# A change to a kernel

A Trainium2 kernel in raw Bass. Each change is traced through the code before it is run; then its result is given, and at the end why.

## The inputs

From the reference program:

~~~python
kernel_name = 'mk_seq_preln_d1_jaxref_r4_e9ffb5'
~~~

The reference program's inputs, by name, type and shape:

~~~text
L0_attn_x: float32 [2, 2048, 256]
L0_attn_Wq: float32 [256, 256]
L0_attn_bq: float32 [256]
L0_attn_Wk: float32 [256, 256]
L0_attn_bk: float32 [256]
L0_attn_Wv: float32 [256, 256]
L0_attn_bv: float32 [256]
L0_attn_Wo: float32 [256, 256]
L0_attn_bo: float32 [256]
L0_attn_decay_params: float32 [16, 2]
L0_attn_mix_weights: float32 [16, 2]
L0_ffn_W1: float32 [1024, 256]
L0_ffn_b1: float32 [1024]
L0_ffn_W2: float32 [256, 1024]
L0_ffn_b2: float32 [256]
~~~

## The kernel

This version passes the check below. Parts that the changes do not touch are left out, as marked.

~~~python
from contextlib import ExitStack
import concourse.bass as bass
from concourse import mybir
F32 = mybir.dt.float32
F16 = mybir.dt.float16
ALU = mybir.AluOpType
ACT = mybir.ActivationFunctionType
AX = mybir.AxisListType
P = 128
BATCH, SEQ, EMBED = 2, 2048, 256
HEADS, HEAD_DIM, DECAYS = 16, 16, 2
FF = 4 * EMBED
EC = EMBED // P
FC = FF // P
BLOCKS = SEQ // P
PAIRS = HEADS // 2
STEPS = BATCH * PAIRS
# ... lines 18 to 22 left out
RAW = len(LEVELS)
# ... lines 24 to 31 left out
QUADS = 16
# ... lines 33 to 35 left out
def normalize(nc, dve, x, out, stats, mv, rstd, spare, step, sqrt_in, sqrt_out, sqrt_count, last,
# ... lines 37 to 39 left out
    step(ins)
# ... lines 41 to 43 left out
    step(ins)
# ... lines 45 to 48 left out
    step(nc.vector.reciprocal(rstd[:], rstd[:]))
# ... lines 50 to 52 left out
def for_groups(eng, body):
    with eng.Fori(0, GROUPS // 2 - 1) as i:
# ... lines 55 to 58 left out
class PairBuilder:
    CHUNKS = 2 * (RAW + 1)
    def __init__(self, nc, scr, sb, sem):
# ... lines 62 to 67 left out
        self.qk_in = sem("qk_in")
        self.decayed_ready, self.hi_ready, self.lo_ready = sem("decayed_ready"), sem("hi_ready"), sem("lo_ready")
    LOADS = 6
    def load(self, sp, pair):
        half = P // 2
        q_rows = self.scr["q"].rearrange("n b m (h r) t -> (b m h) r n t", r=ROWS)[pair]
        sp.dma_start(self.qk[0:half], q_rows).then_inc(self.qk_in, QUADS)
        k_rows = self.scr["k"].rearrange("b m (h r) t -> (b m h) r t", r=ROWS)[pair]
        sp.dma_start(self.qk[half:P], k_rows.unsqueeze(1).broadcast_to([ROWS, DECAYS, SEQ])
                     ).then_inc(self.qk_in, QUADS)
        factors = self.scr["table"].rearrange("(h s) n x -> h s n x", s=2)[pair % PAIRS]
        for k in range(2):
            for s in range(2):
                first = k * half + s * ROWS
                sp.dma_start(self.table[first:first + ROWS],
                             factors[s].unsqueeze(0).broadcast_to([HEAD_DIM, DECAYS, 2 * HALF])
                             ).then_inc(self.qk_in, QUADS)
    def loaded(self, builds):
        return self.LOADS * QUADS * (builds + 1)
# ... lines 87 to 106 left out
    def cast(self, act, c, builds):
        level, side = self.at(c)
        if level < RAW:
            act.wait_ge(self.decayed_ready, (self.CHUNKS - 2) * builds + c - 1)
        self.nc.scalar.copy(self.half_view(self.hi[:, level], level, side), self.source(c)).then_inc(self.hi_ready, 1)
    def rest(self, eng, ops, c, builds):
        level, side = self.at(c)
        eng.wait_ge(self.hi_ready, self.CHUNKS * builds + c + 1)
        ops.tensor_tensor(self.half_view(self.lo[:, level], level, side), self.source(c),
                                     self.half_view(self.hi[:, level], level, side), ALU.subtract).then_inc(self.lo_ready, 1)
def token_block(nc, a, keep, builder, scr):
    ident, wot = keep["ident"], keep["wot"]
    with ExitStack() as ctx:
        def sb(name, shape, dt=F32):
            return ctx.enter_context(nc.sbuf_tensor(name, shape, dt))
        def sem(name):
            return ctx.enter_context(nc.semaphore(name))
# ... lines 124 to 182 left out
        def _(sp):
            def load_x(g, u):
                sp.dma_start(x[:, u], x_groups[g]).then_inc(x_loaded[u], QUADS)
            def store(b, at, kb, g, u, x_after=True, first_pair=False):
# ... lines 187 to 192 left out
                if first_pair:
                    builder.load(sp, 0)
# ... lines 195 to 213 left out
            with sp.Fori(0, HALF_GROUPS // 2) as i:
# ... lines 215 to 227 left out
        def _(pool):
# ... lines 229 to 245 left out
            while n < HALF:
                top = min(n, HALF - 1 - n)
                if top > 0:
                    ins = nc.gpsimd.tensor_tensor(power[:, :, n + 1:n + 1 + top], power[:, :, 1:1 + top],
# ... lines 250 to 253 left out
                ins = nc.gpsimd.tensor_tensor(power[:, :, 2 * HALF - 2 * n:2 * HALF - n], down,
# ... lines 255 to 265 left out
            for at, n, first in sides:
                nc.gpsimd.tensor_tensor(hat_part[:, at:at + n], power[:, 0, first:first + n],
                                        mix_h[:, 0:1].broadcast_to([HEADS, n]), ALU.mult)
                ins = nc.gpsimd.tensor_tensor(hat[:, at:at + n], power[:, 1, first:first + n],
# ... lines 270 to 284 left out
            pool.wait_ge(builder.qk_in, builder.loaded(0))
            for c in range(2, builder.CHUNKS):
                if c >= 4:
                    pool.wait_ge(builder.lo_ready, c - 1)
                builder.multiply(c)
        @block.vector
        def _(dve):
# ... lines 292 to 301 left out
            def x_hat_of(g, u, meanwhile=None):
                taken = [0]
                def step(ins):
                    taken[0] += 1
                    ins.then_inc(dve_step, 1)
                    dve.wait_ge(dve_step, DVE_STEPS * g + taken[0])
                dve.wait_ge(x_loaded[u], QUADS * (g // 2 + 1))
                normalize(nc, dve, x[:, u], x[:, u], stats, mv, rstd, spare, step, sqrt_in, sqrt_out, g + 1,
# ... lines 310 to 353 left out
            def body(g, u, more, rests=()):
# ... lines 355 to 362 left out
                if more >= 1:
                    x_t_of(g + 1, 1 - u)
                if more >= 2:
# ... lines 366 to 370 left out
                for c in rests:
                    builder.rest(dve, nc.vector, c, 0)
            with dve.Fori(0, HALF_GROUPS // 2) as i:
# ... lines 374 to 380 left out
        def _(act):
# ... lines 382 to 416 left out
            def body(g, u, more, casts=()):
                if more >= 1:
                    x_t_of(g + 1, 1 - u)
                if more >= 2:
                    root(g + 2)
                for c in casts:
                    if c == 0:
                        act.wait_ge(builder.qk_in, builder.loaded(0))
                    builder.cast(act, c, 0)
# ... lines 426 to 432 left out
            with act.Fori(0, HALF_GROUPS // 2) as i:
# ... lines 434 to 439 left out
            for c in (8, 9):
                builder.cast(act, c, 0)
            act.wait_ge(later_in, 3 * QUADS)
        @block.tensor
        def _(pe):
# ... lines 445 to 453 left out
                for ec in range(EC):
                    for fc in range(EC):
                        last = nc.tensor.transpose(qk_bank[:, m, (ec * EC + fc) * P:(ec * EC + fc + 1) * P],
                                                   wn[:, m, fc, ec * P:(ec + 1) * P], ident[:])
                last.then_inc(w_turned, 1)
            pe.sem_inc(turned, 1)
            pe.sem_inc(qk_done, 8)
            pe.wait_ge(ident_done, 1)
            turn_x(0, 0)
            pe.wait_ge(w_in, 4 * QUADS)
            for m in (2, 1, 0, 3):
                turn_w(m)
            pe.wait_ge(sums_ready, 2)
            nc.tensor.matmul(v_bank[:, 0, 0:2], ones[:], abs_sum[:], start=True, stop=True).then_inc(total_ready, 1)
            pe.wait_ge(w_taken, 4)
            pe.wait_ge(w_lo_ready, 3)
            pe.wait_ge(cuts_ready, 1)
            def body(g, u, more):
                pe.wait_ge(xt_dve, g + 2)
                pe.wait_ge(xt_act, g + 2)
                pe.wait_ge(v_taken, 2 * g + 2)
                parts = [(c, x_part, w_part) for c in range(EC)
                         for x_part, w_part in ((xt_hi, w_hi), (xt_lo, w_hi), (xt_hi, w_lo))]
                for t in range(TILES):
                    for j, (c, x_part, w_part) in enumerate(parts):
                        last = nc.tensor.matmul(v_bank[:, t // 2, (t % 2) * EMBED:(t % 2 + 1) * EMBED],
                                                x_part[:, u, c, t * P:(t + 1) * P], w_part[:, 2, c],
                                                start=(j == 0), stop=(j == len(parts) - 1), skip_group_check=True)
                    if t % 2:
                        last.then_inc(v_done, 1)
                if more >= 1:
                    turn_x(g + 1, 1 - u)
                for k, (w, m) in enumerate(((1, 0), (1, 1), (0, 0), (0, 1))):
                    if k == 0:
                        pe.wait_ge(k_taken, 2 * g + 2)
                    if k == 2:
                        pe.wait_ge(q_taken, 2 * g + 2)
                    for j, (c, x_part, w_part) in enumerate(parts):
                        last = nc.tensor.matmul(qk_bank[:, k], w_part[:, w, c, m * P:(m + 1) * P], x_part[:, u, c],
                                                start=(j == 0), stop=(j == len(parts) - 1))
                    last.then_inc(qk_done, 1)
            for_groups(pe, body)
SLOTS = BLOCKS * 2
UNIT_SLOTS = BLOCKS // 2
UNITS = 4
LEAD = UNIT_SLOTS + 4
RING = 3
ITEMS = 4
RED_SLOT, TURN_SLOT = 4, 5
RING_STEP = ITEMS * SLOTS + UNITS
AHEAD_ITEMS = ITEMS * LEAD + 1
EXPS = 2 * SLOTS
def ring_item(slot, k):
    turns = sum(1 for s in range(min(slot, 0), max(slot, 0)) if s % UNIT_SLOTS == TURN_SLOT and s >= 1 - UNIT_SLOTS)
    return ITEMS * slot + k + (turns if slot > 0 else -turns)
def score_parts(block, side):
    at = block * P
    parts = []
    for level, hs in enumerate(LEVELS):
        mate = (at // hs) ^ 1
        for col in range(mate * hs, (mate + 1) * hs, min(hs, 512)):
            parts.append((level, col, min(hs, 512)))
    parts.append((RAW, at, P))
    return [p for p in parts if side is None or p[1] // HALF == side]
def attention_block(nc, keep, builder, scr):
    ident = keep["ident"]
    with ExitStack() as ctx:
        def sb(name, shape, dt=F32):
            return ctx.enter_context(nc.sbuf_tensor(name, shape, dt))
        def sem(name):
            return ctx.enter_context(nc.semaphore(name))
        q_stack = [sb(f"q_stack{h}", [STACK + MAXROWS, 2, RAW + 1, HALF], F16) for h in range(2)]
        k_stack = [sb(f"k_stack{h}", [STACK + MAXROWS, RAW + 1, SEQ], F16) for h in range(2)]
        probs = sb("probs", [P, 4, HALF])
        diag = [sb(f"diag{h}", [P, BLOCKS, P]) for h in range(2)]
        mask = [sb(f"mask{h}", [P, P]) for h in range(2)]
        v_ones = [sb(f"v_ones{h}", [P, BLOCKS, ROWS]) for h in range(2)]
        part_max = sb("part_max", [P, 2, UNIT_SLOTS, 5])
        row_max = sb("row_max", [P, 2, UNIT_SLOTS])
        max_repeated = sb("max_repeated", [P, MAXROWS * RAW, UNIT_SLOTS])
        max_rows = sb("max_rows", [MAXROWS * RAW * UNIT_SLOTS, P], F16)
        scrap = sb("scrap", [UNIT_SLOTS, 1])
        unit = sb("unit", [P, 1])
        warm = sb("warm", [P, 1])
        heads_out = sb("heads_out", [P, 2, 512])
        tile = [ctx.enter_context(nc.psum_tensor(f"tile{t}", [P, 2, 512], F32)) for t in range(2)]
        ring = ctx.enter_context(nc.psum_tensor("ring", [P, RING, 512], F32))
        acc = ctx.enter_context(nc.psum_tensor("acc", [P, 512], F32))
        tile_full = sem("tile_full")
        exp_done = sem("exp_done")
        probs_used = sem("probs_used")
        ring_full = sem("ring_full")
        ring_free = sem("ring_free")
        acc_full, acc_free = sem("acc_full"), sem("acc_free")
        out_stored = [sem(f"out_stored{h}") for h in range(2)]
        blocks_seen = sem("blocks_seen")
        max_ready, max_seen = sem("max_ready"), sem("max_seen")
        repeated_ready = sem("repeated_ready")
        rows_ready, rows_in = sem("rows_ready"), sem("rows_in")
        diag_ready = sem("diag_ready")
        stack_free = [sem(f"stack_free{h}") for h in range(2)]
        raw_in = [sem(f"raw_in{h}") for h in range(2)]
        k_in = [[sem(f"k_in{h}_{x}") for x in range(2)] for h in range(2)]
        q_in = [[sem(f"q_in{h}_{x}") for x in range(2)] for h in range(2)]
        mask_in = [sem(f"mask_in{h}") for h in range(2)]
        v_in = [sem(f"v_in{h}") for h in range(2)]
        qk_in, lo_ready = builder.qk_in, builder.lo_ready
        unit_ready, const_ready = sem("unit_ready"), sem("const_ready")
        LO_ROWS = RAW * UNIT_SLOTS
        CHUNKS = builder.CHUNKS
        PART_DMAS = 3
        block = ctx.enter_context(nc.Block())
        masks = bass.AP(scr["hat"].tensor, P - 1, [[4 * P * P, PAIRS], [2 * P * P, 2], [2 * P - 1, P], [1, P]])
        order = [("rest", 0), ("rest", 1), ("product", 2)]
        for c in range(3, CHUNKS):
            order += [("product", c), ("rest", c - 1)]
        order.append(("rest", CHUNKS - 1))
        pool_steps = (order[:5], order[5:14], order[14:], [])
        hi_slot = (0, 1, 4, 5, 7, 8, 10, 12, 14, 15)
        @block.sync
        def _(sp):
            def load_part(h, k, done, level, count, first, columns):
                row = (2 * k + h) * ROWS
                hi, lo = builder.hi, builder.lo
                for j, part in enumerate((hi, lo, hi) if k else (hi, hi, lo)):
                    src = part[row:row + ROWS, level:level + count, first:first + columns]
                    if k:
                        dst = k_stack[h][j * ROWS:(j + 1) * ROWS, level:level + count, first:first + columns]
                    elif columns == HALF:
                        dst = q_stack[h][j * ROWS:(j + 1) * ROWS, first // HALF, level:level + count]
                    else:
                        dst = q_stack[h][j * ROWS:(j + 1) * ROWS, :, level]
                    sp.dma_start(dst, src).then_inc(done, QUADS)
            def load_raw(h, builds):
                sp.wait_ge(lo_ready, CHUNKS * (builds - 1) + 2)
                for k in range(2):
                    load_part(h, k, raw_in[h], RAW, 1, 0, SEQ)
            def load_q(h, half):
                load_part(h, 0, q_in[h][half], 0, RAW, half * HALF, HALF)
            def load_k(h, levels=(0, 1)):
                for x in levels:
                    load_part(h, 1, k_in[h][x], 2 * x, 2, 0, SEQ)
            def load_v(h, pair):
                sp.dma_start(v_ones[h][:], scr["v"].rearrange("b (h s) p k c -> (b h) s p k c", s=2)[pair, h]
                             ).then_inc(v_in[h], QUADS)
            def load_mask(h, pair):
                sp.dma_start(mask[h][:], masks[pair % PAIRS, h]
                             ).then_inc(mask_in[h], QUADS)
            def store_max_rows(h, half, count):
                sp.wait_ge(rows_ready, count)
                sp.dma_start(q_stack[h][STACK:STACK + MAXROWS, half, 0:RAW],
                             max_rows[:]).then_inc(rows_in, QUADS)
            def store_out(i, u):
                sp.wait_ge(acc_free, UNITS * i + u + 2)
                h, half = u // 2, u % 2
                row = (i // PAIRS) * HEADS + i * 2 + (half * HEADS + h)
                sp.dma_start(scr["out"].rearrange("b f h r t -> (b f h) r t")[row], heads_out[:, u % 2]
                             ).then_inc(out_stored[u % 2], QUADS)
            load_q(0, 0)
            load_k(0)
            load_mask(0, 0)
            load_raw(0, 1)
            load_mask(1, 0)
            load_q(0, 1)
            load_v(0, 0)
            load_raw(1, 1)
# ... lines 620 to 666 stand in the diff
                for h in range(2):
                    for done in (q_in[h][0], q_in[h][1], k_in[h][level // 2]):
                        pool.wait_ge(done, PART_DMAS * QUADS * builds)
            def free(c, builds):
                level, side = builder.at(c)
                if side == 0 and level != 3:
                    level_free(level, builds)
                if c == 2:
                    pool.wait_ge(qk_in, builder.loaded(builds))
                pool.wait_ge(lo_ready, CHUNKS * builds + max(c - 1, 2))
            def diag_minus_max(h, half, count):
                pool.wait_ge(max_ready, count)
                part = diag[h][:, half * UNIT_SLOTS:(half + 1) * UNIT_SLOTS]
                nc.gpsimd.tensor_tensor(part, part, row_max[:, half].unsqueeze(2).broadcast_to([P, UNIT_SLOTS, P]),
# ... lines 681 to 687 stand in the diff
                            free(c, i + 1)
                            builder.multiply(c)
# ... lines 690 to 695 stand in the diff
                if c == 0:
                    act.wait_ge(qk_in, builder.loaded(builds))
                    for h in range(2):
                        act.wait_ge(raw_in[h], 2 * PART_DMAS * QUADS * builds)
                builder.cast(act, c, builds)
            act.sem_inc(acc_free, 1)
            for h in range(2):
                act.sem_inc(out_stored[h], QUADS)
            act.wait_ge(unit_ready, 1)
            for h in range(2):
                rows = k_stack[h][STACK:STACK + MAXROWS, 0:RAW].rearrange("p l x -> p (l x)")
                nc.scalar.copy(rows, unit[STACK:STACK + MAXROWS].broadcast_to([MAXROWS, RAW * SEQ])
                               ).then_inc(const_ready, 1)
            def repeat_max(par, count):
                act.wait_ge(max_ready, count)
                nc.scalar.copy(max_repeated[:], row_max[:, par].unsqueeze(1).broadcast_to([P, MAXROWS * RAW, UNIT_SLOTS])
                               ).then_inc(repeated_ready, 1)
# ... lines 713 to 719 stand in the diff
                    nc.scalar.copy(heads_out[:, u % 2], acc[:]).then_inc(acc_free, 1)
# ... lines 721 to 728 stand in the diff
                                             scale=1.0 / (SCALE * SCALE * HEAD_DIM ** 0.5)).then_inc(exp_done, 1)
# ... lines 730 to 741 stand in the diff
                return ring[:, n % RING]
            def max_block(slot, b, i):
                h, q = b // BLOCKS % 2, b % BLOCKS
                out = part_max[:, b // UNIT_SLOTS % 2, b % UNIT_SLOTS]
                for k in range(ITEMS):
                    n = ring_item(slot, k)
                    if q == 0 and k == ITEMS - 1:
                        dve.wait_ge(mask_in[h], QUADS * (i + 1 + b // SLOTS))
                    dve.wait_ge(ring_full, n + AHEAD_ITEMS + 1)
                    if k < ITEMS - 1:
                        nc.vector.tensor_reduce(out[:, k:k + 1], ring_bank(n), AX.X, ALU.max).then_inc(ring_free, 1)
                        continue
                    nc.vector.tensor_reduce(out[:, 3:4], ring_bank(n)[:, 0:3 * P], AX.X,
                                            ALU.max).then_inc(blocks_seen, 1)
                    nc.vector.tensor_tensor_reduce(out=diag[h][:, q], in0=ring_bank(n)[:, 3 * P:4 * P], in1=mask[h][:],
                                                   scale=1.0, scalar=-3.0e38, op0=ALU.mult, op1=ALU.max,
                                                   accum_out=out[:, 4:5]).then_inc(ring_free, 1)
            def finish_max(par, seen, count):
                dve.wait_ge(blocks_seen, seen)
                if count is not None:
                    dve.wait_ge(diag_ready, count)
                nc.vector.tensor_reduce(row_max[:, par], part_max[:, par], AX.X, ALU.max).then_inc(max_ready, 1)
            def split_max(slot, unit_count):
                n = ring_item(slot, ITEMS)
                dve.wait_ge(ring_full, n + AHEAD_ITEMS + 1)
                if unit_count is not None:
                    dve.wait_ge(rows_in, QUADS * unit_count)
                src = ring_bank(n)[0:MAXROWS * LO_ROWS, 0:P]
                nc.vector.tensor_scalar(max_rows[:], src, -1.0 / MAXUNIT, None, ALU.mult).then_inc(max_seen, 1)
                dve.wait_ge(max_seen, (unit_count if unit_count is not None else 0) + 1)
                nc.vector.scalar_tensor_tensor(out=max_rows[LO_ROWS:], in0=src[LO_ROWS:], scalar=-1.0 / MAXUNIT,
                                               in1=max_rows[LO_ROWS:], op0=ALU.mult,
                                               op1=ALU.subtract).then_inc(rows_ready, 1)
                nc.vector.tensor_copy(scrap[:], src[0:UNIT_SLOTS, 0:1]).then_inc(ring_free, 1)
            nc.vector.memset(unit[:], MAXUNIT).then_inc(unit_ready, 1)
            for s in range(-LEAD, 0):
                max_block(s, s + LEAD, 0)
                if s % UNIT_SLOTS == RED_SLOT and s + LEAD >= UNIT_SLOTS:
# ... lines 780 to 795 stand in the diff
                h, q = b // BLOCKS % 2, b % BLOCKS
                q0 = q * P % HALF
                parts = score_parts(q, None)
                banks = [[parts[0]], [parts[1]], [parts[2]], parts[3:]]
                for k in ks:
                    n = ring_item(slot, k)
                    if n + AHEAD_ITEMS - RING + 1 > 0:
                        pe.wait_ge(ring_free, n + AHEAD_ITEMS - RING + 1)
                    need = {(0, 0): (k_in[h][0], q_in[h][0]), (0, 3): (k_in[h][1],),
                            (UNIT_SLOTS, 0): (q_in[h][1],)}.get((q, k), ())
                    for done in need:
                        pe.wait_ge(done, PART_DMAS * QUADS * (i + 1 + b // SLOTS))
                    if (q, k) == (0, 3):
                        pe.wait_ge(raw_in[h], 2 * PART_DMAS * QUADS * (i + 1 + b // SLOTS))
                    col = 0
                    for j, (level, first, width) in enumerate(banks[k]):
                        last = nc.tensor.matmul(ring[:, n % RING, col:col + width],
                                                q_stack[h][0:STACK, q // UNIT_SLOTS, level, q0:q0 + P],
                                                k_stack[h][0:STACK, level, first:first + width],
                                                start=(j == 0), stop=True, skip_group_check=True)
                        col += width
                    last.then_inc(ring_full, 1)
            def turn_max(slot, count):
                n = ring_item(slot, ITEMS)
                pe.wait_ge(ring_free, n + AHEAD_ITEMS - RING + 1)
                pe.wait_ge(repeated_ready, count)
                nc.tensor.transpose(ring[0:MAXROWS * LO_ROWS, n % RING, 0:P],
                                    max_repeated[:].rearrange("p r b -> p (r b)"), ident[:]).then_inc(ring_full, 1)
            def scores(t):
                u, kb = t // BLOCKS, t % BLOCKS
                h, half = u // 2, u % 2
                pe.wait_ge(exp_done, t + 1)
                started = set()
                for level, first, width in score_parts(kb, half):
                    col = first - half * HALF
                    bank, at = col // 512, col % 512
                    out = tile[t % 2][:, bank, at:at + width]
                    if level == RAW:
                        last = nc.tensor.matmul(out, diag[h][:, kb], ident[:], is_transpose=True,
                                                start=bank not in started, stop=True, skip_group_check=True)
                    else:
                        last = nc.tensor.matmul(out, k_stack[h][:, level, kb * P:(kb + 1) * P],
                                                q_stack[h][:, half, level, col:col + width],
                                                start=bank not in started, stop=True, skip_group_check=True)
                    started.add(bank)
                last.then_inc(tile_full, 1)
            def products(j):
                u = j // UNIT_SLOTS
                h = u // 2
                for par in range(2):
                    t = 2 * j + par
                    pe.wait_ge(exp_done, t + 3)
                    for qt in range(2):
                        row = (2 * par + qt) * ROWS
                        last = nc.tensor.matmul(acc[row:row + ROWS], v_ones[h][:, t % BLOCKS],
                                                probs[:, t % 4, qt * 512:(qt + 1) * 512],
                                                start=(j % UNIT_SLOTS == 0), stop=(j % UNIT_SLOTS == UNIT_SLOTS - 1),
                                                skip_group_check=True)
                        if j % (2 * UNIT_SLOTS) == 2 * UNIT_SLOTS - 1 and (par, qt) == (0, 0):
                            last.then_inc(stack_free[h], 1)
                        if j % UNIT_SLOTS == UNIT_SLOTS - 1 and (par, qt) == (0, 1):
                            last.then_inc(probs_used, 1)
                last.then_inc(acc_full if j % UNIT_SLOTS == UNIT_SLOTS - 1 else probs_used, 1)
            pe.sem_inc(probs_used, 2)
            pe.sem_inc(stack_free[1], 1)
            for s in range(-LEAD, 0):
                max_scores(s, s + LEAD, range(ITEMS), 0)
# ... lines 863 to 880 stand in the diff
                            pe.wait_ge(acc_free, UNITS * i + j // UNIT_SLOTS + 1)
# ... lines 882 to 892 stand in the diff
    with ExitStack() as ctx:
        def sb(name, shape, dt=F32):
            return ctx.enter_context(nc.sbuf_tensor(name, shape, dt))
        def sem(name):
            return ctx.enter_context(nc.semaphore(name))
        w1t = sb("w1t", [P, EC, FF], F16)
        w2t = sb("w2t", [P, FC, EMBED], F16)
        sums_in = sb("sums_in", [P, 2, EC, 2, GROUP])
        p_sums_in = sb("p_sums_in", [P, 2, 2, PART])
        p_sums = sb("p_sums", [P, PART])
        inv = sb("inv", [P, PART])
        inv_all = sb("inv_all", [P, 2, EC, GROUP])
        x_in = sb("x_res", [P, 2, TILES, EMBED])
        sums = sb("sums", [P, EC, GROUP])
        heads = sb("heads", [P, EC, GROUP])
        x_bias = sb("x_bias", [P, TILES, EMBED])
        y = sb("y", [P, TILES, EMBED])
        y_bias = sb("y_bias", [P, 2, TILES, EMBED])
        z = sb("z", [P, TILES, EMBED])
        z_hi = sb("z_hi", [P, EC, GROUP], F16)
        z_lo = sb("z_lo", [P, EC, GROUP], F16)
        hidden = sb("hidden", [P, FC, GROUP])
        h_hi = sb("h_hi", [P, FC, GROUP], F16)
        h_lo = sb("h_lo", [P, FC, GROUP], F16)
        result = sb("result", [P, 2, TILES, EMBED])
        stats = sb("stats2", [P, TILES, 6])
        mv = sb("mv2", [P, TILES, 2])
        rstd = sb("rstd2", [P, TILES])
        spare = sb("spare2", [P, 1])
        up = ctx.enter_context(nc.psum_tensor("up", [P, 2, GROUP], F32))
        attn = ctx.enter_context(nc.psum_tensor("attn", [P, TILES, EMBED], F32))
        turn = ctx.enter_context(nc.psum_tensor("turn2", [P, EC, GROUP], F32))
        down = ctx.enter_context(nc.psum_tensor("down", [P, TILES, EMBED], F32))
        loaded = [sem(f"loaded{u}") for u in range(2)]
        stored = [sem(f"out_done{u}") for u in range(2)]
        heads_ready, x_bias_ready, attn_done, y_ready, y_bias_ready = (
            sem("heads_ready"), sem("x_bias_ready"), sem("attn_done"), sem("y_ready"), sem("y_bias_ready"))
        sqrt_in, sqrt_out, z_ready, turned = sem("sqrt_in2"), sem("sqrt_out2"), sem("z_ready"), sem("turned2")
        z_hi_ready, z_lo_ready = sem("z_hi_ready"), sem("z_lo_ready")
        up_done, up_taken, h_hi_ready, h_lo_ready = sem("up_done"), sem("up_taken"), sem("h_hi_ready"), sem("h_lo_ready")
        down_done, result_ready, dve_step = sem("down_done"), sem("result_ready"), sem("dve_step2")
        w_turned, w_taken = sem("ffn_w_turned"), sem("ffn_w_taken")
        p_sums_loaded = [sem(f"p_sums_loaded{u}") for u in range(2)]
        p_sums_added, inv_ready, inv_stored = sem("p_sums_added"), sem("inv_ready"), sem("inv_stored")
        inv_in = [sem(f"inv_in{u}") for u in range(2)]
        W_BANKS = 4
        LOADS = 2 * EC + 1
        TURN_AT = 6
        DVE_STEPS = 4
        LOOPED = GROUPS - 2
        block = ctx.enter_context(nc.Block())
        x_groups = a["x"].rearrange("b s e -> (b s) e").rearrange("(g t p) e -> g p t e", t=TILES, p=P)
        out_groups = out.rearrange("b s e -> (b s) e").rearrange("(g t p) e -> g p t e", t=TILES, p=P)
# ... lines 946 to 951 left out
        def _(sp):
# ... lines 953 to 956 left out
            def load(pair, u):
                for c in range(EC):
                    for r in range(2):
                        sp.dma_start(sums_in[:, u, c, r], out_scr[pair, u, c, r]).then_inc(loaded[u], QUADS)
                sp.dma_start(x_in[:, u], x_groups[pair * 2 + u]).then_inc(loaded[u], QUADS)
# ... lines 962 to 970 left out
            def body(pair, u, load_next=True):
                g = pair * 2 + u
                if load_next:
# ... lines 974 to 976 left out
                    load(pair + 1, u)
# ... lines 978 to 986 left out
            load(0, 0)
            spread_inverse(0, 0)
            store_inverse(1)
            load(0, 1)
            spread_inverse(1, 1)
            with sp.Fori(0, LOOPED // 2) as i:
# ... lines 993 to 999 left out
        def _(pool):
            def add_out_bias(g, u):
                pool.wait_ge(loaded[u], LOADS * QUADS * (g // 2 + 1))
                nc.gpsimd.tensor_tensor(x_bias[:], x_in[:, u], lead(keep["bo_all"][:], TILES), ALU.add
                                        ).then_inc(x_bias_ready, 1)
            def add_ffn_bias(g, u, seen):
                pool.wait_ge(y_ready, g + 1)
                pool.wait_ge(result_ready, seen)
                nc.gpsimd.tensor_tensor(y_bias[:, u], y[:], lead(keep["b2_all"][:], TILES), ALU.add
                                        ).then_inc(y_bias_ready, 1)
            def body(g, u, more):
                if more:
# ... lines 1012 to 1015 left out
                if more:
# ... lines 1017 to 1021 left out
        def _(act):
# ... lines 1023 to 1028 left out
            def body(g, u, more):
# ... lines 1030 to 1033 left out
                if more:
# ... lines 1035 to 1046 left out
        def _(dve):
            def divide(g, u):
                dve.wait_ge(inv_in[u], EC * QUADS * (g // 2 + 1))
                dve.wait_ge(loaded[u], LOADS * QUADS * (g // 2 + 1))
# ... lines 1051 to 1060 left out
            def residual(g, first=False):
# ... lines 1062 to 1068 left out
                def step(ins):
                    taken[0] += 1
                    ins.then_inc(dve_step, 1)
                    dve.wait_ge(dve_step, DVE_STEPS * g + taken[0])
                normalize(nc, dve, y, z, stats, mv, rstd, spare, step, sqrt_in, sqrt_out, g + 1,
# ... lines 1074 to 1077 left out
            def body(g, u, more):
                if more:
# ... lines 1080 to 1083 left out
                if more:
                    residual(g + 1)
                if more == 2:
                    invert(g + 2, u, True)
                if more:
# ... lines 1089 to 1101 left out
        def _(pe):
# ... lines 1103 to 1119 left out
            def body(g, u, more):
# ... lines 1121 to 1130 left out
                if more:
                    attn_product(g + 1)
                pe.wait_ge(result_ready, g + 1)
                for f in range(FC):
                    if more and f == TURN_AT:
# ... lines 1136 to 1166 left out
def build(nc, a, out):
    scr = {
# ... lines 1169 to 1171 left out
        "v": nc.dram_tensor("v_scratch", [BATCH, HEADS, P, BLOCKS, ROWS], F32).ap(),
# ... lines 1173 to 1176 left out
    with ExitStack() as ctx:
        def sb(name, shape, dt=F32):
            return ctx.enter_context(nc.sbuf_tensor(name, shape, dt))
# ... lines 1180 to 1183 left out
        with ExitStack() as scores:
            builder = PairBuilder(nc, scr, lambda name, shape, dt=F32: scores.enter_context(nc.sbuf_tensor(name, shape, dt)),
                                  lambda name: scores.enter_context(nc.semaphore(name)))
            token_block(nc, a, keep, builder, scr)
            attention_block(nc, keep, builder, scr)
# ... lines 1189 to 1203 left out
~~~

## The check

Each version is built for the chip and then run in the instruction-level simulator with its race detector on. The run must end, and the outputs must be finite and agree with the reference within bounds. A version can fail by a data race, a semaphore race, a deadlock, NaN or inf, wrong values, a read of memory that it has not written, or a refusal by the build. The simulator fills memory that was never written with NaN and refuses most reads of bytes that still belong to an earlier tile.

## Change 1, to the kernel above

~~~diff
--- before.py
+++ after.py
@@ -620,47 +620,53 @@
             load_q(1, 0)
             builder.load(sp, 1)
             store_max_rows(0, 0, 1)
-            with sp.Fori(0, STEPS) as i:
+            def step(i, more):
                 sp.wait_ge(stack_free[1], i + 1)
                 load_k(1)
                 load_q(1, 1)
                 sp.wait_ge(acc_free, UNITS * i + 1)
                 load_v(1, i)
                 store_max_rows(0, 1, UNITS * i + 2)
-                sp.wait_ge(blocks_seen, SLOTS * i + BLOCKS + 1)
-                load_mask(0, (i + 1) % STEPS)
-                load_raw(0, i + 2)
+                if more:
+                    sp.wait_ge(blocks_seen, SLOTS * i + BLOCKS + 1)
+                    load_mask(0, i + 1)
+                    load_raw(0, i + 2)
                 store_out(i, 0)
                 store_max_rows(1, 0, UNITS * i + 3)
-                sp.wait_ge(lo_ready, CHUNKS * (i + 1) + 6)
-                sp.wait_ge(stack_free[0], i + 1)
-                load_k(0, levels=(0,))
-                sp.wait_ge(lo_ready, CHUNKS * (i + 2))
-                load_q(0, 0)
-                load_k(0, levels=(1,))
-                load_q(0, 1)
+                if more:
+                    sp.wait_ge(lo_ready, CHUNKS * (i + 1) + 6)
+                    sp.wait_ge(stack_free[0], i + 1)
+                    load_k(0, levels=(0,))
+                    sp.wait_ge(lo_ready, CHUNKS * (i + 2))
+                    load_q(0, 0)
+                    load_k(0, levels=(1,))
+                    load_q(0, 1)
                 store_out(i, 1)
-                load_v(0, (i + 1) % STEPS)
+                if more:
+                    load_v(0, i + 1)
                 store_max_rows(1, 1, UNITS * i + 4)
-                builder.load(sp, (i + 2) % STEPS)
-                sp.wait_ge(blocks_seen, SLOTS * i + 2 * BLOCKS + 1)
-                load_mask(1, (i + 1) % STEPS)
-                load_raw(1, i + 2)
+                if more:
+                    builder.load(sp, (i + 2) % STEPS)
+                    sp.wait_ge(blocks_seen, SLOTS * i + 2 * BLOCKS + 1)
+                    load_mask(1, i + 1)
+                    load_raw(1, i + 2)
                 store_out(i, 2)
-                load_q(1, 0)
-                store_max_rows(0, 0, UNITS * i + 5)
+                if more:
+                    load_q(1, 0)
+                    store_max_rows(0, 0, UNITS * i + 5)
                 store_out(i, 3)
+            with sp.Fori(0, STEPS - 1) as i:
+                step(i, True)
+            step(STEPS - 1, False)
             for h in range(2):
                 sp.wait_ge(out_stored[h], (2 * STEPS + 1) * QUADS)
-                sp.wait_ge(mask_in[h], QUADS * (STEPS + 1))
-                sp.wait_ge(raw_in[h], 2 * PART_DMAS * QUADS * (STEPS + 1))
-                sp.wait_ge(q_in[h][0], PART_DMAS * QUADS * (STEPS + 1))
-                for done in (q_in[h][1], k_in[h][0], k_in[h][1]):
-                    sp.wait_ge(done, PART_DMAS * QUADS * (STEPS + 1 - h))
-            sp.wait_ge(v_in[0], QUADS * (STEPS + 1))
-            sp.wait_ge(v_in[1], QUADS * STEPS)
-            sp.wait_ge(qk_in, builder.loaded(STEPS + 1))
-            sp.wait_ge(rows_in, QUADS * (UNITS * STEPS + 1))
+                sp.wait_ge(mask_in[h], QUADS * STEPS)
+                sp.wait_ge(raw_in[h], 2 * PART_DMAS * QUADS * STEPS)
+                for done in (*q_in[h], *k_in[h]):
+                    sp.wait_ge(done, PART_DMAS * QUADS * STEPS)
+                sp.wait_ge(v_in[h], QUADS * STEPS)
+            sp.wait_ge(qk_in, builder.loaded(STEPS))
+            sp.wait_ge(rows_in, QUADS * UNITS * STEPS)
         @block.gpsimd
         def _(pool):
             def level_free(level, builds):
@@ -681,7 +687,7 @@
                                         ALU.subtract).then_inc(diag_ready, 1)
             pool.sem_inc(diag_ready, 1)
             diag_minus_max(0, 0, 1)
-            with pool.Fori(0, STEPS) as i:
+            with pool.Fori(0, STEPS - 1) as i:
                 for u in range(1, UNITS + 1):
                     for step, c in pool_steps[u - 1]:
                         if step == "product":
@@ -690,6 +696,8 @@
                         else:
                             builder.rest(pool, nc.gpsimd, c, i + 1)
                     diag_minus_max((u // 2) % 2, u % 2, UNITS * i + u + 1)
+            for u in range(1, UNITS):
+                diag_minus_max((u // 2) % 2, u % 2, UNITS * (STEPS - 1) + u + 1)
         @block.scalar
         def _(act):
             def cast(c, builds):
@@ -713,7 +721,7 @@
             nc.scalar.activation(warm[:], ident[:, 0:1], ACT.Exp)
             repeat_max(0, 1)
             act.sem_inc(exp_done, 2)
-            with act.Fori(0, STEPS) as i:
+            def step(i, more):
                 def take_unit(u):
                     act.wait_ge(acc_full, UNITS * i + u + 1)
                     act.wait_ge(out_stored[u % 2], QUADS * (2 * i + u // 2 + 1))
@@ -721,8 +729,8 @@
                 for s in range(SLOTS):
                     act.wait_ge(probs_used, s + 1)
                     for t in (2 * s, 2 * s + 1):
-                        if s % UNIT_SLOTS == TURN_SLOT and t % 2:
-                            u = s // UNIT_SLOTS + 1
+                        u = s // UNIT_SLOTS + 1
+                        if s % UNIT_SLOTS == TURN_SLOT and t % 2 and (more or u < UNITS):
                             repeat_max(u % 2, UNITS * i + u + 1)
                         act.wait_ge(tile_full, t + 1)
                         nc.scalar.activation(probs[:, t % 4], tile[t % 2][:].rearrange("p a b -> p (a b)"), ACT.Exp,
@@ -730,12 +738,15 @@
                     if s % UNIT_SLOTS == 0 and s > 0:
                         take_unit(s // UNIT_SLOTS - 1)
                     for c in range(CHUNKS):
-                        if hi_slot[c] == s:
+                        if more and hi_slot[c] == s:
                             cast(c, i + 1)
                 take_unit(UNITS - 1)
+            with act.Fori(0, STEPS - 1) as i:
+                step(i, True)
                 act.drain()
                 act.sem_inc(probs_used, -SLOTS)
                 act.sem_inc(tile_full, -EXPS)
+            step(STEPS - 1, False)
         @block.vector
         def _(dve):
             def ring_bank(n):
@@ -780,16 +791,26 @@
                     finish_max(0, s + LEAD + 1, None)
                 if s % UNIT_SLOTS == TURN_SLOT and s + LEAD >= UNIT_SLOTS:
                     split_max(s, None)
-            with dve.Fori(0, STEPS) as i:
+            def step(i, more):
                 for s in range(SLOTS):
-                    max_block(s, s + LEAD, i)
+                    if more or s + LEAD < SLOTS:
+                        max_block(s, s + LEAD, i)
                     u = s // UNIT_SLOTS + 1
+                    if not more and u == UNITS:
+                        continue
                     if s % UNIT_SLOTS == RED_SLOT:
-                        finish_max(u % 2, SLOTS * i + s + LEAD + 1, UNITS * i + u)
+                        seen = SLOTS * i + s + LEAD + 1
+                        if not more and s + LEAD >= SLOTS:
+                            dve.wait_ge(ring_free, ring_item(SLOTS - LEAD - 1, ITEMS - 1) + AHEAD_ITEMS + 1)
+                            seen = SLOTS * STEPS
+                        finish_max(u % 2, seen, UNITS * i + u)
                     if s % UNIT_SLOTS == TURN_SLOT:
                         split_max(s, UNITS * i + u)
+            with dve.Fori(0, STEPS - 1) as i:
+                step(i, True)
                 dve.drain()
                 dve.sem_inc(ring_full, -RING_STEP)
+            step(STEPS - 1, False)
         @block.tensor
         def _(pe):
             def max_scores(slot, b, ks, i):
@@ -863,18 +884,21 @@
                 if s % UNIT_SLOTS == TURN_SLOT and s + LEAD >= UNIT_SLOTS:
                     turn_max(s, 1)
             pe.wait_ge(const_ready, 2)
-            with pe.Fori(0, STEPS) as i:
+            def step(i, more):
                 for s in range(SLOTS):
+                    ahead = more or s + LEAD < SLOTS
                     if s % UNIT_SLOTS == 0:
                         u = s // UNIT_SLOTS
                         pe.wait_ge(rows_in, QUADS * (UNITS * i + u + 1))
                         pe.wait_ge(diag_ready, UNITS * i + u + 2)
                     scores(2 * s)
-                    max_scores(s, s + LEAD, (0, 1), i)
+                    if ahead:
+                        max_scores(s, s + LEAD, (0, 1), i)
                     scores(2 * s + 1)
                     if s == SLOTS - 1:
                         products(s - 1)
-                    max_scores(s, s + LEAD, (2, 3), i)
+                    if ahead:
+                        max_scores(s, s + LEAD, (2, 3), i)
                     j = s if s == SLOTS - 1 else s - 1
                     if j >= 0:
                         if j % UNIT_SLOTS == 0:
@@ -882,11 +906,14 @@
                         if j % (2 * UNIT_SLOTS) == 0:
                             pe.wait_ge(v_in[j // (2 * UNIT_SLOTS)], QUADS * (i + 1))
                         products(j)
-                    if s % UNIT_SLOTS == TURN_SLOT:
+                    if s % UNIT_SLOTS == TURN_SLOT and (more or s + UNIT_SLOTS < SLOTS):
                         turn_max(s, UNITS * i + s // UNIT_SLOTS + 2)
+            with pe.Fori(0, STEPS - 1) as i:
+                step(i, True)
                 pe.drain()
                 pe.sem_inc(exp_done, -EXPS)
                 pe.sem_inc(ring_free, -RING_STEP)
+            step(STEPS - 1, False)
 def ffn_block(nc, a, keep, scr, out):
     ident, wot, ternary = keep["ident"], keep["wot"], keep["ternary"]
     PART = HEADS * GROUP // P
~~~

### Trace

1. Hunks, in order.
- sync: loop cut to STEPS-1 = 15 trips plus a peeled `step(15, False)`. The next-pair loads of k/q/v/mask/raw, `builder.load`, and `store_max_rows(0, 0, UNITS*i+5)` become conditional. Closing waits are lowered on mask_in, raw_in, q_in, k_in, v_in, qk_in and rows_in.
- gpsimd: 15 trips, then three `diag_minus_max` calls (diag, row_max, diag_ready).
- scalar: peeled step without casts and without the u=4 `repeat_max`. The decrements of probs_used and tile_full stay in the loop.
- vector: peeled step drops `max_block` from slot 20 on and the u=4 finish/split. A new wait on ring_free appears at slot 20, and the ring_full decrement stays in the loop.
- tensor: peeled step drops `max_scores` from slot 20 on and `turn_max` at slot 29. The exp_done and ring_free decrements stay in the loop.

2. Constants: SLOTS 32, UNIT_SLOTS 8, LEAD 12, ITEMS 4, RING 3, UNITS 4, STEPS 2*8 = 16, RING_STEP 4*32+4 = 132, AHEAD_ITEMS 49.

3. Closing waits on sync: do the totals match?
- mask_in[h], raw_in[h] and q_in[0][0..1]: one initial load plus 15, giving 16.
- k_in[0][x]: 1 + 15 = 16. q_in[1][0]: 1 + 15 = 16.
- k_in[1], q_in[1][1] and v_in[1]: loaded in all 16 steps. v_in[0]: 1 + 15.
- qk_in: the token block's load, `builder.load(sp, 1)`, and 15 in the loop give 17 loads, and `loaded(16)` is LOADS*QUADS*17.
- rows_in: 1 + 4*15 + 3 = 64 = UNITS*STEPS.
All totals match.

4. Peeled sync step: are the remaining waits reachable, if the other engines progress? `stack_free[1]` >= 16 is the primed 1 plus 15. `store_max_rows` needs rows_ready 62, 63 and 64; `split_max` supplies 1 + 60 + 3 = 64 if all three peeled ones run. `store_out(15, 3)` needs acc_free 65, which is 1 primed plus 64. The dropped waits on blocks_seen and lo_ready preceded only dropped loads. The `q_stack` max rows written in step 15 were last read in step 14, covered by stack_free[0] >= 15 (waited in trip 14) and stack_free[1] >= 16. Closed, subject to `split_max`.

5. gpsimd and scalar. The last `diag_minus_max` waits max_ready 62, 63, 64. `repeat_max` at slots 5, 13 and 21 waits 62, 63, 64. `finish_max` gives 1 + 60 + 3 = 64. Casts and builds 1..15 happen in trips 0..14, and build 15 is what step 15 reads. The unused load of pair 0 in trip 14 still follows `sp.wait_ge(lo_ready, CHUNKS * (i + 2))`. The counts hold.

6. New vector wait at slot 20: is blocks_seen alone insufficient, and is the ring_free wait sound? In the loop, `seen` covers block s+12, whose first reduce follows the previous block's `tensor_tensor_reduce`. In the peeled step the last block is 31, at slot 19, and its `accum_out=out[:, 4:5]` write increments ring_free only. The value asked is ring_item(19, 3)+50. ring_item(19, 3) = 76 + 3 + two turns (slots 5 and 13) = 81, so 131. Every ring item raises ring_free once. The prologue has 12*4 + 1 = 49 items, because of its turn slots (`s % UNIT_SLOTS == TURN_SLOT`) only s=-3 passes `s + LEAD >= UNIT_SLOTS`. Each full trip adds 132 and the tensor queue takes 132 off, so step 15 starts from 49. Slots 0..19 add 80, and the turns at slots 5 and 13 add 2: 131. Met exactly.

7. Could that wait be met by the pre-decrement value, up to 181? Vector has already passed `ring_full` >= 131 for item 81. That requires tensor increments of step 15, which stand after `pe.sem_inc(ring_free, -RING_STEP)`, itself after `pe.drain()`. The decrement is therefore ordered before the wait. blocks_seen: 12 + 480 + 20 = 512 = SLOTS*STEPS, also exact.

8. Tensor ring waits, first and middle trips. In the loop at slot 21, `max_scores` has issued items 86..89 (slot 21) after 82..85 (slot 20). `turn_max` takes n = ring_item(21, 4) = 84 + 4 + 2 = 90 and waits `ring_free` >= 90 + 49 - 3 + 1 = 137. In a full trip, ring_free reaches 49 + 88 = 137 once item 87 is consumed, which is the intended lag of three banks. Correct for trips 0..14.

9. Same place in the peeled step. `ahead` is false from slot 20 on (20 + 12 = 32 is not below 32), so items 82..89 are never issued. `turn_max(21, 64)` is still called: 21 % 8 == 5 and `s + UNIT_SLOTS < SLOTS` is 29 < 32. It still computes n = ring_item(21, 4) = 90, since `ring_item` knows nothing of the skipped slots. It therefore waits for 137. Who could raise ring_free past 131? The only increments are in `max_block` and `split_max`, both on vector. `max_block` is skipped for s >= 20.

10. Vector side: does the third `split_max` raise it? `split_max(21, 63)` first waits `ring_full` >= 90 + 49 + 1 = 140. ring_full also starts step 15 from a base of 49 and reaches 131 after item 81. The next increment would be `turn_max`'s own transpose, behind the 137 wait, and even that would give only 132. Vector waits for 140 while tensor waits for 137; neither is reachable. Even were tensor let through, vector would remain stuck.

11. Are the turns at slots 5 and 13 sound? n = 24 and n = 57 (52 + 4 + 1) wait for 71 and 104. All earlier items were issued there, so both pass. The trouble begins only at slot 21.

12. Consequences and other engines. Tensor never reaches slot 22, so scalar stops at later tile_full counts, and sync stops at `store_max_rows(1, 1, 64)`, as rows_ready stays at 63. No left-out line lies inside `turn_max`, `split_max`, `max_block` or the tensor and vector loops that would add increments.

13. Any failure before that? `finish_max` at slot 20 writes `row_max[:, 1]`. Its earlier readers were the gpsimd subtraction, covered by `dve.wait_ge(diag_ready, count)`, and the scalar repeat for count 62. That repeat feeds the transpose of slot 5, whose item vector consumed before. Ordered. The peeled constants of mask waits are i+1 = 16, which are supplied. Nothing earlier is found.

14. Weighing: the ring numbering at slot 21 of the peeled step is off by the eight skipped items on both sides, so tensor and vector block on every schedule. The sync totals and the new ring_free wait close. The forecast is a hang in the last step, with tensor at ring_free 131 against 137 and vector at ring_full 131 against 140.

Verdict before the run: it deadlocks (chance of passing: 2 in 100).

### Result

The version deadlocked.

~~~text
DeadlockException: Deadlock detected!
simulate(): machine quiescent with 7 timeline(s) still parked — deadlock:
  Core 0: DVE waits for PE, PE waits for DVE.
  The program has branches, so an instruction said to be still to come may never run.
  Core 0: DVE is stuck at I-2658 (EventSemaphore, just before kernel.py:781): ring_full (Sem145) is 131 and must be >= 140. PE I-4171 (Matmult, kernel.py:843) would add 1, but comes 1 instruction after I-4170, where PE is stuck; DVE I-2450 (Drain, just before kernel.py:763) has lowered it.
  Core 0: PE is stuck at I-4170 (EventSemaphore, just before kernel.py:843): ring_free (Sem146) is 131 and must be >= 137. DVE I-2662 (TensorCopy, kernel.py:786) would add 1, but comes 3 instructions after I-2658, where DVE is stuck; PE I-3637 (EventSemaphore, just after kernel.py:871) has lowered it.
  Core 0: ACT is stuck at I-1908 (Activation, kernel.py:736): tile_full (Sem142) is 44 and must be >= 45. PE I-4174 (Matmult, kernel.py:858) would add 1, but comes 3 instructions after I-4170, where PE is stuck; 19 more instructions would add to it; ACT I-1780 (EventSemaphore, just after kernel.py:728) has lowered it.
  Core 0: PL is stuck at I-4331 (EventSemaphore, just before kernel.py:1030): barrier_Pool_Activation_PE_DVE_SP_gather (Sem96) is 0 and must be >= 4. SP I-4328 (Drain) would add 1, but comes 13 instructions after I-1369, where SP is stuck; 7 more instructions would add to it.
  ... the rest is left out
~~~

## Trying a fix

Steps 8 to 10 found it: item 90 at slot 21 gives PE's ring_free 131 against 137 (I-4170) and DVE's ring_full 131 against 140 (I-2658). Both sides must number this turn 82, subtracting the eight items skipped at slots 20 and 21.

~~~diff
--- before.py
+++ after.py
@@ -773,6 +773,6 @@
                     dve.wait_ge(diag_ready, count)
                 nc.vector.tensor_reduce(row_max[:, par], part_max[:, par], AX.X, ALU.max).then_inc(max_ready, 1)
-            def split_max(slot, unit_count):
-                n = ring_item(slot, ITEMS)
+            def split_max(slot, unit_count, skipped=0):
+                n = ring_item(slot, ITEMS) - skipped
                 dve.wait_ge(ring_full, n + AHEAD_ITEMS + 1)
                 if unit_count is not None:
@@ -806,5 +806,5 @@
                         finish_max(u % 2, seen, UNITS * i + u)
                     if s % UNIT_SLOTS == TURN_SLOT:
-                        split_max(s, UNITS * i + u)
+                        split_max(s, UNITS * i + u, 0 if more else ITEMS * max(s + LEAD + 1 - SLOTS, 0))
             with dve.Fori(0, STEPS - 1) as i:
                 step(i, True)
@@ -837,6 +837,6 @@
                         col += width
                     last.then_inc(ring_full, 1)
-            def turn_max(slot, count):
-                n = ring_item(slot, ITEMS)
+            def turn_max(slot, count, skipped=0):
+                n = ring_item(slot, ITEMS) - skipped
                 pe.wait_ge(ring_free, n + AHEAD_ITEMS - RING + 1)
                 pe.wait_ge(repeated_ready, count)
@@ -908,5 +908,6 @@
                         products(j)
                     if s % UNIT_SLOTS == TURN_SLOT and (more or s + UNIT_SLOTS < SLOTS):
-                        turn_max(s, UNITS * i + s // UNIT_SLOTS + 2)
+                        turn_max(s, UNITS * i + s // UNIT_SLOTS + 2,
+                                 0 if more else ITEMS * max(s + LEAD + 1 - SLOTS, 0))
             with pe.Fori(0, STEPS - 1) as i:
                 step(i, True)
~~~

At slot 21 the turn becomes item 82. Tensor waits for ring_free 129, reached once item 79 has freed bank 1; its transpose raises ring_full to 132, exactly what vector then asks. Slots 5 and 13 subtract nothing, and the loop is unchanged. Both engines derive the same bank. The remaining risk is a race or count in the tail of the peeled step that the deadlock hid; the printed totals for rows_in, diag_ready and acc_free close. Chance of passing: 90 in 100.

The patched version passed the check.

The run confirms that tensor and vector both get past slot 21, and that the lowered closing waits and the vector wait of step 6 hold in the check; the patched version was not run on a chip. The patch cures the fault: both engines subtract the same eight items, so waits and bank agree. It adds no wait and gives up no part of the change. The two `skipped` arguments were only tested together.

## Why change 1 failed

The rule comes from the code. The ring's waits are cumulative counts, so an item's number must equal the number of items issued before it in the same step. Before the change every step, the last one included, issued all items of all 32 slots, so `ring_item` was such a number at every slot.

A chip would hang too, since every instruction that could still raise either semaphore stands behind one of the two waits. The Trainium skill's page "Debugging Trainium Hangs" lists an unsatisfiable set of semaphore waits as a usual cause.

The trace in hindsight. The forecast was right. Steps 9 and 10 decided it, with the figures of the message. Step 12's halt of tensor in slot 21 agrees with `tile_full` at 44, two score tiles for each of slots 0 to 21.

The first run settles that both engines get past the turns of slots 5 and 13, and that vector gets past its new slot-20 wait for 131. The patched version keeps the lowered closing waits of step 3 and the new wait of steps 6 and 7, and it passed. Step 3 counts the token block's `builder.load(sp, 0)`, whose surroundings are partly left out; the pass supports that count.

To carry over. When a peeled last trip skips producers in a ring guarded by cumulative semaphores, recompute the item number, the bank and both wait values of every item still issued after the first skipped one, and compare them with the increments that remain.
